# A change to a kernel

A Trainium2 kernel in Tile. Each change is traced through the code before it is run; then its result is given, and at the end why.

## The inputs

From the reference program:

~~~python
kernel_name = 'mk_flamingo_gated_d4_seqx_r8_4cd68b'
~~~

The reference program's inputs, by name, type and shape:

~~~text
x: float32 [16, 128, 128]
ctx_1024: float32 [16, 128, 128]
mask_1x1xSxS2_ik0: int32 [1, 1, 128, 128]
g_xattn: float32 [4]
g_ffn: float32 [4]
L0_ffn_Wr: float32 [128, 8]
L0_ffn_Wg: float32 [8, 128, 256]
L0_ffn_Wu: float32 [8, 128, 256]
L0_ffn_Wd: float32 [8, 256, 128]
L1_xattn_hW: float32 [128, 128]
L1_xattn_hb: float32 [128]
L1_xattn_cW: float32 [128, 128]
L1_xattn_cb: float32 [128]
L1_xattn_qW: float32 [128, 128]
L1_xattn_qb: float32 [128]
L1_xattn_kW: float32 [128, 128]
L1_xattn_kb: float32 [128]
L1_xattn_vW: float32 [128, 128]
L1_xattn_vb: float32 [128]
L1_xattn_oW: float32 [128, 128]
L1_xattn_ob: float32 [128]
L1_ffn_router_w: float32 [16, 128]
L1_ffn_bias: float32 [16]
L1_ffn_gate_w: float32 [16, 128, 128]
L1_ffn_up_w: float32 [16, 128, 128]
L1_ffn_down_w: float32 [16, 128, 128]
L1_ffn_sh_gate_w: float32 [128, 256]
L1_ffn_sh_up_w: float32 [128, 256]
L1_ffn_sh_down_w: float32 [256, 128]
L2_xattn_Wq: float32 [128, 128]
L2_xattn_bq: float32 [128]
L2_xattn_Wk: float32 [128, 128]
L2_xattn_bk: float32 [128]
L2_xattn_Wv: float32 [128, 128]
L2_xattn_bv: float32 [128]
L2_xattn_Wo: float32 [128, 128]
L2_xattn_bo: float32 [128]
L2_ffn_slot_init: float32 [64, 128]
L2_ffn_slot_scale: float32 [64, 1]
L2_ffn_w1: float32 [64, 256]
L2_ffn_b1: float32 [64]
L2_ffn_w2: float32 [64, 64]
L2_ffn_b2: float32 [64]
L2_ffn_gru_wih: float32 [384, 128]
L2_ffn_gru_whh: float32 [384, 128]
L2_ffn_gru_bih: float32 [384]
L2_ffn_gru_bhh: float32 [384]
L2_ffn_wv: float32 [128, 128]
L2_ffn_bv: float32 [128]
L2_ffn_wo: float32 [128, 128]
L2_ffn_bo: float32 [128]
L2_ffn_tau: float32 [1]
L3_xattn_w_q: float32 [128, 128]
L3_xattn_b_q: float32 [128]
L3_xattn_w_k: float32 [128, 128]
L3_xattn_b_k: float32 [128]
L3_xattn_w_v: float32 [128, 128]
L3_xattn_b_v: float32 [128]
L3_xattn_w_o: float32 [128, 128]
L3_xattn_b_o: float32 [128]
L3_ffn_gate_w: float32 [32, 128]
L3_ffn_gate_bias: float32 [32]
L3_ffn_w_gate: float32 [32, 64, 128]
L3_ffn_w_up: float32 [32, 64, 128]
L3_ffn_w_down: float32 [32, 128, 64]
L3_ffn_sh_gate: float32 [128, 128]
L3_ffn_sh_up: float32 [128, 128]
L3_ffn_sh_down: float32 [128, 128]
~~~

## The kernel

This version passes the check below. Parts that the changes do not touch are left out, as marked.

~~~python
from contextlib import ExitStack
import numpy as np
import concourse.bass as bass
import concourse.tile as tile
from concourse import mybir
from concourse._compat import with_exitstack
from concourse.masks import make_identity
F32 = mybir.dt.float32
BF16 = mybir.dt.bfloat16
I32 = mybir.dt.int32
AF = mybir.ActivationFunctionType
ALU = mybir.AluOpType
AX = mybir.AxisListType
P = 128
B = 16
GB = 4
NG = B // GB
GT = GB * P
D = 128
CH = 512
EPS = 1e-5
NH = 16
DK = 8
NSLOT = 64
LOWEST = -3.0e38
BIG = 2.0**100
LAG = 2
VB = 24 + NH * 32
BYE = 1
NT = (NG - BYE) * GB
EXPERTS, CHOSEN = {0: 8, 1: 16}, {0: 2, 1: 4}
NBLK = {i: (CHOSEN[i] * NT * P + EXPERTS[i] * (P - 1)) // P for i in (0, 1)}
COLS = ["hb", "cb", "qb", "kb", "bq2", "bk2", "bq3", "bk3", "ihr", "ihz", "ihn", "hhr", "hhz", "hhn"]
ROWS = [
# ... lines 35 to 37 left out
NROWS = sum(n for _, n in ROWS)
CONSTS = [("hm", 4), ("up", 128), ("lt4", 16), ("lt8", 64), ("lt16", 256)]
NCONSTS = sum(n for _, n in CONSTS)
def offsets(pack):
    at, n = {}, 0
    for name, width in pack:
        at[name] = (n, width)
        n += width
    return at
@with_exitstack
def flamingo(ctx, tc, x_in, ctx_in, mask_in, w1, w2, w3, wslot, wsmall, slots, cols_in, rows_in, consts_in,
             gu0, dn0, gu1, dn1, gu3, dn3, out):
    nc = tc.nc
    PSUM = bass.MemoryType.PSUM
    const = ctx.enter_context(tc.tile_pool(name="const", bufs=1))
    wffn = ctx.enter_context(tc.tile_pool(name="wffn", bufs=1))
    act = ctx.enter_context(tc.tile_pool(name="act", bufs=2))
    work = ctx.enter_context(tc.tile_pool(name="work", bufs=2))
    small = ctx.enter_context(tc.tile_pool(name="small", bufs=2))
    ps_mm = ctx.enter_context(tc.tile_pool(name="ps_mm", bufs=4, space=PSUM))
    ps_x = ctx.enter_context(tc.tile_pool(name="ps_x", bufs=3, space=PSUM))
    ps_acc = ctx.enter_context(tc.tile_pool(name="ps_acc", bufs=1, space=PSUM))
    dram = ctx.enter_context(tc.tile_pool(name="dram", bufs=4, space=bass.MemoryType.DRAM))
    bcast = ctx.enter_context(tc.tile_pool(name="bcast", bufs=6))
    side = ["m"]
    def tag_of(name):
        return name + side[0]
    def bank(name, m=None):
        m = side[0] == "m" if m is None else m
        return (ps_mm if m else ps_x).tile([P, CH], F32, tag="mm" if m else "gu", name=name)
    def mm_tile():
        return bank("mm")
    def tr_tile():
        return bank("tr")
    def acc_tile():
        return ps_acc.tile([P, CH], F32, tag="acc", name="acc") if side[0] != "m" else bank("po")
    def split(ap, n=GB):
        return ap.rearrange("p (t d) -> p t d", t=n)
    def bc(ap, axis, n):
        a = ap.unsqueeze(axis)
        shape = list(a.shape)
        shape[axis] = n
        return a.to_broadcast(shape)
    def mm(o, l, r, start=True, stop=True):
        nc.tensor.matmul(out=o, lhsT=l, rhs=r, start=start, stop=stop)
    def load(name, src, dtype=F32):
        t = const.tile(list(src.shape), dtype, tag=name, name=name)
        nc.sync.dma_start(t[:], src)
        return t
    X, C = [], []
    def load_group(g):
        xg = const.tile([P, GB, D], F32, tag=f"x{g}", name=f"x{g}")
        nc.sync.dma_start(xg[:], x_in[g * GB:(g + 1) * GB].rearrange("b s d -> s b d"))
        X.append(xg)
        cg = act.tile([P, GB, D], F32, tag="oT" if g < 2 else "qT", name="cg")
        nc.sync.dma_start(cg[:], ctx_in[g * GB:(g + 1) * GB].rearrange("b s d -> s b d"))
        C.append(cg)
    def blank(name, shape):
        t = const.tile(shape, F32, tag=name, name=name)
        nc.gpsimd.memset(t[:], 0.0)
        return t
    def weights_by_head(name, src):
        t = blank(name, [P, 4, P])
        for n in range(2):
            for s in range(2):
                o = t[:, 2 * n + s, :].rearrange("p (i x) -> p i x", i=4)
                a = src[:, n * D + 64 * s:n * D + 64 * s + 64].rearrange("p (j i d) -> p j i d", j=2, i=4)
                for j in range(2):
                    nc.sync.dma_start(o[:, :, DK * j:DK * j + DK], a[:, j])
        return t
    wall = wffn.tile([P, 4 * 3 * CH], F32, tag="wall", name="wall")
    def load_ffn(layer):
# ... lines 110 to 112 left out
        if shared:
            t = wffn.tile([P, shared, 3, P], F32, tag="ws", name="ws" + name)
# ... lines 115 to 121 left out
        def load_four(k0):
            e = slice(k0 // n, (k0 + 4) // n)
            for a in range(2):
                nc.sync.dma_start(v[:, e, a], gu[:, (2 * k0 + 4 * a) * P:(2 * k0 + 4 * a + 4) * P]
                                  .rearrange("p (j f) -> p j f", f=n * P))
            nc.sync.dma_start(v[:, e, 2], dn[:, k0:k0 + 4].rearrange("p (j k) d -> p j (k d)", k=n))
# ... lines 128 to 135 left out
    WIDE = {0: 2, 1: 4, 3: 4}
    LOADS = {0: ("0", gu0, dn0, 16, 0), 1: ("1", gu1, dn1, 18, 2), 3: ("3", gu3, dn3, 17, 1)}
    FW = {}
# ... lines 139 to 146 left out
    at = dict(offsets(CONSTS))["up"][0]
# ... lines 148 to 150 left out
    WS = load("wslot", wslot)
    SL = load("slots", slots)
    WO3 = const.tile([P, 2, D], F32, tag="wo3", name="wo3")
    for u in range(2):
        nc.sync.dma_start(WO3[u * P // 2:(u + 1) * P // 2], w3[:, 3 * D:].rearrange("(s p) d -> p s d", s=2))
    ROW, CON = offsets(ROWS), offsets(CONSTS)
    def row(name):
        at, n = ROW[name]
        return rows[:, at:at + n]
    def col(name):
        i = COLS.index(name)
        return cols[:, i:i + 1]
    def con(name):
        at, n = CON[name]
        return consts[:, at:at + n]
    vp = blank("vp", [P, GB, VB])
    xd, yd = [{i: dram.tile([NBLK[i] * P, D], F32, tag=f"{n}{i}", name=f"{n}{i}", bufs=1) for i in (0, 1)}
              for n in ("xd", "yd")]
    def blank_rows(layer, engine):
        zeros, z0 = vp[:].rearrange("p t x -> p (t x)"), xd[layer][:].rearrange("(p r) d -> p (r d)", p=P)
        for i in range(0, NBLK[layer] * D, GB * VB):
            n = min(GB * VB, NBLK[layer] * D - i)
            engine.dma_start(z0[:, i:i + n], zeros[:, :n])
    blank_rows(0, nc.scalar)
    ident = const.tile([P, P], F32, tag="ident", name="ident")
    make_identity(nc, ident)
    tri = const.tile([P, P], F32, tag="tri", name="tri")
# ... lines 178 to 180 left out
    neghalf = const.tile([P, GB], F32, tag="neghalf", name="neghalf")
    nc.gpsimd.memset(neghalf[:], -0.5)
    ones = const.tile([P, P], F32, tag="ones", name="ones")
    nc.gpsimd.memset(ones[:], 1.0)
    counted = work.tile([P, NBLK[1]], I32, tag="rcw", name="counted")
    nc.gpsimd.iota(counted[:], pattern=[[1, NBLK[1]]], base=0, channel_multiplier=0)
    count = const.tile([P, NBLK[1]], F32, tag="count", name="count")
    nc.gpsimd.tensor_copy(count[:], counted[:])
    tgx = const.tile([P, 4], F32, tag="tgx", name="tgx")
    nc.scalar.activation(tgx[:], gates[:, 0:4], AF.Tanh)
    tgf = const.tile([P, 4], F32, tag="tgf", name="tgf")
    nc.scalar.activation(tgf[:], gates[:, 4:8], AF.Tanh)
    def transposed(src, tag, pool, bufs):
        pt = tr_tile()
        for t in range(GB):
            nc.tensor.transpose(pt[:, t * P:(t + 1) * P], src[:, t, :], ident[:])
        o = pool.tile([P, GT], F32, tag=tag, name=tag, bufs=bufs)
        nc.any.tensor_copy(o[:], pt[:])
        return o
    def normed(g, xn=None):
        x = X[g]
        st = small.tile([P, GB, 6], F32, tag=tag_of("st"), name="st")
        mv = small.tile([P, GB, 2], F32, tag=tag_of("mv"), name="mv")
# ... lines 204 to 207 left out
        ve = small.tile([P, GB], F32, tag=tag_of("ve"), name="ve")
        nc.vector.tensor_scalar(ve[:], mv[:, :, 1], EPS, None, ALU.add)
        rs = small.tile([P, GB], F32, tag=tag_of("rs"), name="rs")
        nc.gpsimd.tensor_tensor(rs[:], ve[:], neghalf[:], ALU.pow)
        if xn is None:
            xn = act.tile([P, GB, D], F32, tag=tag_of("xn"), name="xn", bufs=1)
# ... lines 214 to 216 left out
    def normed_T(g):
        xn = normed(g)
        return xn, transposed(xn, tag_of("xnT"), act, 2 if side[0] == "x" else 1)
    def add_gated(g, y, gate):
        nc.vector.scalar_tensor_tensor(X[g][:], y, gate, X[g][:], ALU.mult, ALU.add)
    def add_row(g, r):
        nc.gpsimd.tensor_tensor(X[g][:], X[g][:], bc(r[:], 1, GB), ALU.add)
    def logits_in(p, xnT, w):
        for t in range(GB):
            mm(p[:, t, :], xnT[:, t * P:(t + 1) * P], w)
    def linear_T(w, src, tag, bias, bufs=None):
        p = mm_tile()
        mm(p[:], w, src[:])
        o = act.tile([P, GT], F32, tag=tag, name=tag, bufs=bufs)
        nc.scalar.activation(o[:], p[:], AF.Identity, bias=bias)
        return o
    def keys_by_head(o, w, src, name, s):
        n = o.shape[2]
        p = mm_tile()
        mm(p[:, :n], w, src)
        for j in range(2):
            nc.vector.tensor_scalar(o[:, j, :], p[:, :n], con("hm")[:, j:j + 1], hcol[f"{name}{s}{j}"], ALU.mult, ALU.add)
    def transpose_probs(p, np_, nk):
        pt = split(tr_tile())
        for j in range(4):
            nc.tensor.transpose(pt[:nk, j, :np_], p[:np_, j, :nk], ident[:np_, :np_])
        o = work.tile([P, 4, P], F32, tag="pts", name="pts", bufs=3)
        nc.any.tensor_copy(o[:nk, :, :np_], pt[:nk, :, :np_])
        return o
    def softmax_exp(s, n, scale):
        k = s.shape[2]
        mx = small.tile([P, 4], F32, tag="mx", name="mx")
        nc.vector.tensor_reduce(mx[:, :n], s, AX.X, ALU.max)
        e = work.tile([P, CH], F32, tag="se", name="se")
        e3 = e[:, :n * k].rearrange("p (n k) -> p n k", n=n)
        nc.vector.tensor_tensor(e3, s, bc(mx[:, :n], 2, k), ALU.subtract)
        nc.scalar.activation(e3, e3, AF.Exp, scale=scale)
        return e3
    def earlier_or_greater(v, n, lt, k, tag):
        nt = v.shape[1]
        both = act.tile([P, 2, nt * n * n], F32, tag="rank_in", name="rank_in", bufs=1)
        gt, eq = both[:, 0, :], both[:, 1, :]
        g4 = gt.rearrange("p (t i j) -> p t i j", t=nt, i=n)
        e4 = eq.rearrange("p (t i j) -> p t i j", t=nt, i=n)
# ... lines 261 to 263 left out
        e3 = eq.rearrange("p (t k) -> p t k", t=nt)
        nc.gpsimd.tensor_tensor(e3, e3, bc(lt, 1, nt), ALU.mult)
        nc.gpsimd.tensor_tensor(gt, gt, eq, ALU.add)
        rank = small.tile([P, nt, n], F32, tag="rank", name="rank")
        nc.vector.tensor_reduce(rank[:], g4, AX.X, ALU.add)
        sel = small.tile([P, nt, n], F32, tag=tag_of("sel"), name="sel", bufs=2 if side[0] == "x" else 1)
        nc.vector.tensor_scalar(sel[:], rank[:], float(k), None, ALU.is_lt)
        return sel
    def room(nt, n, k, **kw):
        v = small.tile([P, nt, n + 8 - k], F32, **kw)
        if k < 8:
            nc.gpsimd.memset(v[:, :, n:], -LOWEST)
        return v[:], v[:, :, 0:n]
    def first(v, n, k):
        nt = v.shape[1]
        m8 = small.tile([P, nt, 8], F32, tag=tag_of("m8"), name="m8", bufs=2 if side[0] == "x" else 1)
        rep = small.tile([P, nt, n + 8 - k], F32, tag=tag_of("rep"), name="rep", bufs=2 if side[0] == "x" else 1)
# ... lines 281 to 286 left out
        sel = small.tile([P, nt, n], F32, tag=tag_of("sel"), name="sel", bufs=2 if side[0] == "x" else 1)
        nc.vector.tensor_tensor(sel[:], rep[:, :, 0:n], v[:, :, 0:n], ALU.not_equal)
        return sel, m8
    def logits_of(xnT, w, n):
        p = split(mm_tile()[:, :GB * n])
        logits_in(p, xnT, w)
        return p
    def over_sum(v, n, tag, pool, eps=None, times=None):
        nt = v.shape[1]
        s = small.tile([P, nt], F32, tag=tag_of("sum"), name="sum")
        nc.vector.tensor_reduce(s[:], v[:], AX.X, ALU.add)
        if eps is not None:
            nc.vector.tensor_scalar(s[:], s[:], eps, None, ALU.add)
        r = small.tile([P, nt], F32, tag=tag_of("rsum"), name="rsum")
        nc.vector.reciprocal(r[:], s[:])
        if times is not None:
            nc.vector.tensor_scalar(r[:], r[:], times, None, ALU.mult)
        o = pool.tile([P, nt, n], F32, tag=tag, name=tag, bufs=1 if tag == "combs" else 2)
        nc.vector.tensor_tensor(o[:], v[:], bc(r[:], 2, n), ALU.mult)
        return o
    def softmax_selected(l, top, sel, n, tag):
        e = small.tile([P, l.shape[1], n], F32, tag=tag_of("sme"), name="sme", bufs=2 if side[0] == "x" else 1)
        nc.vector.tensor_tensor(e[:], l, bc(top, 2, n), ALU.subtract)
        nc.scalar.activation(e[:], e[:], AF.Exp)
        nc.vector.tensor_tensor(e[:], e[:], sel[:], ALU.mult)
        return over_sum(e, n, "combs" if side[0] == "s" else "comb", act)
    def grouped_route(p, bias, n, ngrp, top_grp, lt, fill, topk, tag, times):
        nt = p.shape[1]
        sc = small.tile([P, nt, n], F32, tag="sc", name="sc")
        nc.scalar.activation(sc[:], p, AF.Tanh, scale=0.5)
        nc.vector.tensor_scalar(sc[:], sc[:], 0.5, 0.5, ALU.mult, ALU.add)
        s = small.tile([P, nt, n], F32, tag="s", name="s", bufs=1)
        nc.vector.tensor_tensor(s[:], sc[:], bc(bias, 1, nt), ALU.add)
        s3 = s[:].rearrange("p t (g k) -> p (t g) k", g=ngrp)
        pairs = small.tile([P, nt * ngrp, 6], F32, tag="pairs", name="pairs", bufs=1)
# ... lines 322 to 324 left out
        more, gs = room(nt, ngrp, top_grp if ngrp == 8 else 8, tag="gs", name="gs")
        nc.vector.tensor_reduce(gs, pairs[:].rearrange("p (t g) k -> p t g k", t=nt), AX.X, ALU.max)
        gm = first(more, ngrp, top_grp)[0] if ngrp == 8 else earlier_or_greater(gs, ngrp, lt, top_grp, "g" + tag)
        gf = small.tile([P, nt, ngrp], F32, tag="gf", name="gf")
# ... lines 329 to 333 left out
        sel, _ = first(more, n, topk)
        tw = small.tile([P, nt, n], F32, tag="tw", name="tw", bufs=1)
        nc.vector.tensor_tensor(tw[:], sc[:], sel[:], ALU.mult)
        return sel, over_sum(tw, n, "comb", act, eps=1e-20, times=times)
    def spread(comb, ne, width):
        pt = tr_tile()
        for t in range(GB):
            nc.tensor.transpose(pt[:ne, t * P:(t + 1) * P], comb[:, t, :], ident[:])
        cT = work.tile([ne, GT], F32, tag="yT", name="combT", bufs=1)
        nc.any.tensor_copy(cT[:], pt[:ne, :])
        rows_d = dram.tile([ne, GT], F32, tag="combD", name="combD")
        nc.sync.dma_start(rows_d[:], cT[:])
        n = max(P // width, 1)
        by = rows_d[:].rearrange("(e s) t -> s e t", s=n)
        out = []
        for e in range(ne // n):
            cb = bcast.tile([P, GT], F32, tag="cb", name="cb")
            for i in range(n):
                k = P // n
                nc.sync.dma_start(cb[i * k:(i + 1) * k], by[i, e:e + 1].to_broadcast([k, GT]))
            out.append(cb)
        return out
    def in_turn(chain, ins):
        if chain:
            tc.add_manual_dep(ins.ins, chain[-1].name,
                              mybir.DependencyInfo(mybir.DependencyClass.NoSync, mybir.DependencyReason.DATA),
                              reason="in_turn")
        chain[:] = [ins.ins]
    def gated(chain, w, xnT, cb, tanh, banks, vector):
        pg, pu = banks
        in_turn(chain, nc.tensor.matmul(out=pg[:], lhsT=w[:, 0], rhs=xnT[:], start=True, stop=True))
        in_turn(chain, nc.tensor.matmul(out=pu[:], lhsT=w[:, 1], rhs=xnT[:], start=True, stop=True))
        sg = work.tile([P, CH], F32, tag="sg", name="sg", bufs=3)
        h = work.tile([P, CH], F32, tag="h", name="h", bufs=3)
        if tanh:
            nc.scalar.activation(sg[:], pg[:], AF.Tanh, scale=0.5)
            nc.vector.scalar_tensor_tensor(sg[:], sg[:], 1.0, pg[:], ALU.add, ALU.mult)
        else:
            nc.scalar.activation(sg[:], pg[:], AF.Silu)
        if cb is None and tanh:
            nc.vector.scalar_tensor_tensor(h[:], sg[:], 0.5, pu[:], ALU.mult, ALU.mult)
        else:
            nc.vector.tensor_tensor(h[:], sg[:], pu[:], ALU.mult)
        if cb is None:
            return h
        hw = work.tile([P, CH], F32, tag="hT", name="hw", bufs=3)
        (nc.vector if vector else nc.gpsimd).tensor_tensor(hw[:], h[:], cb[:], ALU.mult)
        return hw
    def values(n, h0, nh, src, bias):
        o = vp[:, 0:n, 24:].rearrange("p t (h x) -> p t h x", h=NH)[:, :, h0:h0 + nh, 0:DK]
        shape = dict(t=n, h=nh)
        nc.vector.tensor_tensor(o, src.rearrange("p (t h d) -> p t h d", **shape),
                                bias.rearrange("p (t h d) -> p t h d", **shape), ALU.add)
    def value(rows, t, h):
        at = 24 + 32 * h - DK * (h % 4)
        return vp[rows, t, at:at + 32]
    def maxima(mp, i, src, n, k):
        nc.vector.tensor_reduce(mp[:, 0:n, 32 * i + 16:32 * i + 18], src, AX.X, ALU.max)
    def weighted(chain, heads, r, first, last):
        for po, jj, vcols, pts, rows in heads:
            in_turn(chain, nc.tensor.matmul(out=po[32 * jj:32 * jj + 32, 0, :], lhsT=vcols, rhs=pts, start=first, stop=last,
                                     skip_group_check=True))
        for po, jj, vcols, pts, rows in heads:
            in_turn(chain, nc.tensor.matmul(out=po[32 * jj:32 * jj + 32, 1, :], lhsT=own[rows, r, :], rhs=pts, start=False,
                                     stop=last, skip_group_check=True))
    def over_weights(o, po, n):
        rc = work.tile([P, P], F32, tag="rcw", name="rcw")
        nc.vector.reciprocal(rc[:, :n], po[:, 1, :])
        nc.vector.tensor_tensor(o, po[:, 0, :], rc[:, :n], ALU.mult)
    CT = []
    def linear_attention(g):
        pt = tr_tile()
        for t in range(GB):
            nc.tensor.transpose(pt[:, t * P:(t + 1) * P], C[g][:, t, :], ident[:])
        cT = const.tile([P, GT], F32, tag=f"cT{g}", name=f"cT{g}")
        nc.any.tensor_copy(cT[:], pt[:])
        CT.append(cT)
        xn = normed(g)
        ps = split(mm_tile())
# ... lines 413 to 415 left out
        sm = work.tile([P, GB, P], F32, tag="pts", name="sm", bufs=3)
# ... lines 417 to 420 left out
        y = work.tile([P, GB, D], F32, tag="se", name="y0")
        nc.vector.tensor_tensor(y[:], po, xn[:], ALU.add)
        add_gated(g, y[:], tgx[:, 0:1])
    def weights_0(p):
        nt = p.shape[1]
        more, l = room(nt, 8, 2, tag="l0", name="l0", bufs=1)
        nc.vector.tensor_copy(l, p)
        sel, m8 = first(more, 8, 2)
        return sel, softmax_selected(l, m8[:, :, 0], sel, 8, "0")
    w = lambda W, i: W[:, i * D:(i + 1) * D]
    def attention_1(g):
        _, xnT = normed_T(g)
# ... lines 433 to 440 left out
        v = act.tile([P, GB, D], F32, tag="a3", name="v1")
# ... lines 442 to 452 left out
        aT = act.tile([P, GT], F32, tag="oT", name="aT")
        nc.vector.tensor_tensor(aT[:], po[:], qT[:], ALU.add)
        py = split(mm_tile())
# ... lines 456 to 458 left out
    def weights_1(p):
        return grouped_route(p, row("r1b"), 16, 4, 2, con("lt4"), 1.0, 4, "1", 1.25)
    scale8 = float(np.float32(1.0 / np.sqrt(DK)))
    def attention_2(g):
        _, xnT = normed_T(g)
        add_row(g, ob2)
        qT = act.tile([P, 2, GT], F32, tag="qT", name="qT2")
        kTm = act.tile([P, 2, 2, GT], F32, tag="kTm", name="kTm2", bufs=1)
# ... lines 467 to 476 left out
        oT = act.tile([P, GT], F32, tag="oT", name="oT2")
        for t in range(GB):
# ... lines 479 to 488 left out
            for i in range(4):
                maxima(mp[:, 2 * t:2 * t + 2], i, ps[i][:].rearrange("p (s j k) -> p s j k", s=2, j=2), 2, P)
            pt = tr_tile()
            for s in range(2):
                nc.tensor.transpose(pt[:, s * P:(s + 1) * P], mp[:, 2 * t + s, :], ident[:])
            nc.vector.tensor_tensor(qT[:, :, b], pt[:, 0:2 * P].rearrange("p (s q) -> p s q", s=2), qT[:, :, b], ALU.add)
            ps = [mm_tile() for _ in range(4)]
            for i in range(4):
# ... lines 497 to 504 left out
            po = acc_tile()[:, 0:2 * P].rearrange("p (i q) -> p i q", i=2)
            chain = []
            for i in range(4):
                pts = work.tile([P, 4, P], F32, tag="pts", name="pts", bufs=3)
                nc.scalar.activation(pts[:], split(ps[i]), AF.Exp, scale=scale8)
                weighted(chain, [(po, jj, value(slice(0, P), t, 4 * jj + i), pts[:, jj, :], slice(0, P)) for jj in range(4)],
                         i, i == 0, i == 3)
            over_weights(oT[:, b], po, P)
        py = split(mm_tile())
        for t in range(GB):
            mm(py[:, t, :], oT[:, t * P:(t + 1) * P], w(W2, 1))
        add_gated(g, py, tgx[:, 2:3])
    N4 = GB * NSLOT
    def slots_2(g):
        xn = normed(g)
        add_row(g, obs)
        yield
        xnT = transposed(xn, "xnTs", act, 1)
        yield
        ph = mm_tile()
        mm(ph[:NSLOT, :], w1a, xnT[:])
        hT = act.tile([NSLOT, GT], F32, tag="a3", name="hTs")
# ... lines 527 to 531 left out
        l = small.tile([P, GB, NSLOT], F32, tag="ls", name="ls", bufs=1)
# ... lines 533 to 542 left out
        wg = work.tile([P, 2, N4], F32, tag="se", name="wg")
# ... lines 544 to 547 left out
        yield
        pt = tr_tile()
        for t in range(GB):
            nc.tensor.transpose(pt[:NSLOT, t * P:(t + 1) * P], alpha[:, t, :], ident[:])
        alT = act.tile([NSLOT, GT], F32, tag="a3", name="alT")
        nc.any.tensor_copy(alT[:], pt[:NSLOT, :])
        yield
        prz, pn = tr_tile(), mm_tile()
# ... lines 556 to 558 left out
        rz = work.tile([P, 2 * N4], F32, tag="sm2", name="rz")
# ... lines 560 to 562 left out
        ns = work.tile([P, 2, N4], F32, tag="sm2", name="ns")
# ... lines 564 to 568 left out
        nc.vector.scalar_tensor_tensor(sn, rz[:, N4:], 1.0, sn, ALU.add, ALU.mult)
        nc.gpsimd.tensor_tensor(sn, sn, n, ALU.add)
        yield
        pv = split(mm_tile())
        for t in range(GB):
            mm(pv[:NSLOT, t, :], sn[:, t * NSLOT:(t + 1) * NSLOT], w(WS, 6))
        sv = work.tile([NSLOT, GB, D], F32, tag="se", name="sv")
# ... lines 576 to 581 left out
        oT = act.tile([P, GT], F32, tag="a3", name="oTs")
        nc.any.tensor_copy(oT[:], po[:])
        yield
        py = split(mm_tile())
# ... lines 586 to 589 left out
    HALF = P // 2
    def attention_3(g):
        _, xnT = normed_T(g)
# ... lines 593 to 595 left out
        qT = act.tile([P, 3 * G2], F32, tag="qT", name="qT3")
        qa, qb = qT[:, 0:GT], qT[:, GT:]
        kTm = act.tile([P, 2, 3 * G2], F32, tag="kTm", name="kTm3", bufs=1)
# ... lines 599 to 614 left out
        oa = act.tile([P, 2, P], F32, tag="oT", name="oa3")
        ob = act.tile([P, 2, HALF], F32, tag="a0", name="ob3")
        for p in range(2):
# ... lines 618 to 624 left out
            for i in range(4):
                maxima(mp[:, 2 * p:2 * p + 2], i, ps[i][:].rearrange("p (u j k) -> p u j k", u=2, j=2), 2, P)
            pt = tr_tile()
            for u in range(2):
                nc.tensor.transpose(pt[:, u * P:(u + 1) * P], mp[:, 2 * p + u, :], ident[:])
            pb = slice(2 * p * P, (2 * p + 2) * P)
            nc.vector.tensor_tensor(qa[:, pb], pt[:, 0:2 * P], qa[:, pb], ALU.add)
            ps = [mm_tile() for _ in range(4)]
            for u in range(2):
# ... lines 634 to 641 left out
            for i in range(4):
                pts = work.tile([P, 4, P], F32, tag="pts", name="pts", bufs=3)
# ... lines 644 to 657 left out
        pt = tr_tile()
# ... lines 659 to 671 left out
        chain = []
        for i in range(4):
            pts = work.tile([P, 4, P], F32, tag="pts", name="pts", bufs=3)
# ... lines 675 to 684 left out
        z = act.tile([P, 2, D], F32, tag="a1", name="z3")
        for p in range(2):
            nc.any.tensor_copy(z[:, p, :], pz[p][:, 0:P])
        py = [mm_tile()[:, 0:2 * P].rearrange("p (p2 d) -> p p2 d", p2=2) for _ in range(2)]
        chain = []
# ... lines 690 to 702 left out
    def weights_3(xnT, tanh):
        p = logits_of(xnT, wsm[:, 24:56], 32)
        return grouped_route(p, row("r3b"), 32, 8, 4, con("lt8"), 0.0, 8, "3", 1.25 if tanh else 2.5)
    SHAPE = {0: (8, 256, tgf[:, 0:1]), 1: (16, 128, tgf[:, 1:2]), 3: (32, 64, tgf[:, 3:4])}
    routed = {}
    def with_tanh(layer, g):
        return layer == 1 or layer == 3 and g < NG - 1
    def routing(layer, g):
        xn = normed(g)
        yield
        xnT = transposed(xn, "xnTx", act, 2)
        yield
        comb = weights_0(logits_of(xnT, wsm[:, 0:8], 8))[1] if layer == 0 else weights_1(logits_of(xnT, wsm[:, 8:24], 16))[1] if layer == 1 else weights_3(xnT, with_tanh(layer, g))[1]
        yield
        ne, width, _ = SHAPE[layer]
        routed[layer, g] = xnT, spread(comb, ne, width)
        yield
    places = {}
    turned = {}
    def choose(layer):
        ne, k = EXPERTS[layer], CHOSEN[layer]
        groups = range(BYE, NG)
        if layer == 0:
            xs = act.tile([P, NT, D], F32, tag="kTm", name="xs", bufs=1)
            xs = [xs[:, i * GB:(i + 1) * GB] for i in range(NG - BYE)]
        else:
            xs = []
        for i, g in enumerate(groups):
            if layer == 1:
                xs.append(split(bcast.tile([P, GT], F32, tag="cb", name="xs")[:]))
# ... lines 733 to 735 left out
        for i, g in enumerate(groups):
            turned[g] = xT = transposed(xs[i], "a0" if layer == 0 or i < 2 else "a1", act, None)
            logits_in(p[:, i * GB:(i + 1) * GB], xT, wsm[:, 0:8] if layer == 0 else wsm[:, 8:24])
        yield
        sel, comb = weights_0(p) if layer == 0 else weights_1(p)
        pc = bank("counts")[:, :(NT + 1) * ne].rearrange("p (t e) -> p t e", e=ne)
        chain = []
        in_turn(chain, nc.tensor.matmul(out=pc[:, 0:NT], lhsT=tri[:], rhs=sel[:], start=True, stop=False,
                                        skip_group_check=True))
        for t in range(NT):
            in_turn(chain, nc.tensor.matmul(out=pc[:, t + 1:NT + 1], lhsT=ones[:], rhs=bc(sel[:, t, :], 1, NT - t),
                                            start=False, stop=t == NT - 1, skip_group_check=True))
        yield
        tmp = act.tile([P, 2 * CH], F32, tag="rank_in", name="rank_in", bufs=1)
        used = [0]
        def part(*shape):
            at = used[0]
            used[0] += int(np.prod(shape))
            return tmp[:, at:used[0]].rearrange("p (a b) -> p a b" if len(shape) == 2 else "p (a b c) -> p a b c",
                                                **dict(zip("abc", shape)))
        cmp = part(ne, NT)
        nc.vector.scalar_tensor_tensor(cmp, bc(pc[:, NT, :], 2, NT), 1.0 / P, bc(count[:, 0:NT], 1, ne), ALU.mult, ALU.is_gt)
        nb = small.tile([P, 3, ne], F32, tag="nb", name="nb", bufs=1)
# ... lines 759 to 765 left out
        if k == 2:
            two = small.tile([P, 3, NT], F32, tag="two", name="two", bufs=1)
# ... lines 768 to 771 left out
        else:
            m8 = small.tile([P, NT, 8], F32, tag="m8m", name="m8", bufs=1)
# ... lines 774 to 776 left out
        to = const.tile([P, k, NT], I32, tag=f"to{layer}", name="to")
        nc.vector.tensor_scalar(to[:], its, -1.0, None, ALU.add)
        for t in range(NT):
            for i in range(k):
                apart(f"xd{layer}", nc.gpsimd.indirect_dma_start(
                    out=xd[layer][:], out_offset=bass.IndirectOffsetOnAxis(ap=to[:, i, t:t + 1], axis=0),
                    in_=xs[t // GB][:, t % GB, :], in_offset=None))
            if layer == 1 and t == NT // 2 - 1:
                yield
        yield
        nc.vector.tensor_tensor(nb[:, 2, :], nb[:, 0, :], nb[:, 1, :], ALU.add)
        by = const.tile([P, k, NT], F32, tag=f"by{layer}", name="by")
        eq = [part(NT, ne) for _ in range(2)]
        for i in range(k):
            nc.vector.tensor_tensor(eq[i % 2], v, bc(its[:, i, :], 2, ne), ALU.is_equal)
            nc.vector.tensor_tensor(eq[i % 2], eq[i % 2], comb[:], ALU.mult)
            nc.vector.tensor_reduce(by[:, i, :], eq[i % 2], AX.X, ALU.add)
        nc.vector.tensor_scalar(by[:], by[:], SHAPE[layer][2], None, ALU.mult)
        nblk = NBLK[layer]
        tmp = act.tile([P, 2 * CH], F32, tag="rank_in", name="rank_in", bufs=1)
# ... lines 797 to 804 left out
        whose = small.tile([1, nblk], I32, tag="whose", name="whose", bufs=1)
        of = part(1, nblk)[0:1, 0]
        nc.vector.tensor_reduce(of, le, AX.X, ALU.add)
        nc.vector.tensor_copy(whose[:], of)
        places[layer] = to, by, whose
        yield
    def apart(key, ins):
        tc.declare_no_dep(ins.ins, group=key, reason="rows of their own")
        tc.add_to_no_dep_group(key, ins.ins)
    def blocks(layer):
        _, _, whose_ = places[layer]
        whose = []
        def name_blocks():
            b0 = len(whose)
            _, more = nc.values_load_multi_w_load_instructions(
                whose_[:, b0:min(b0 + 32, nblk)], engines=tuple(getattr(mybir.EngineType, e) for e in ("PE", "Activation", "Pool")),
                min_val=0, max_val=4 * 3 * CH - (6 if layer == 0 else 9) * P,
                skip_runtime_bounds_check_because="sums of one step for each expert before")
            whose.extend(more)
        nblk, xd_, yd_ = NBLK[layer], xd[layer], yd[layer]
        m, nc_ = (2, 2) if layer == 0 else (4, 1)
        chain, behind, outs = [], [], []
        def rows_of(d, b0, n):
            return d[b0 * P:(b0 + n) * P, :].rearrange("(b t) d -> t b d", t=P)
        def down():
            b0, n, h = behind.pop(0)
            acc = split(acc_tile())
            for i in range(n):
                for c in range(nc_):
                    at = (4 + c) * P if layer == 0 else 8 * P
                    in_turn(chain, nc.tensor.matmul(out=acc[:, i, :], lhsT=h[:, (nc_ * i + c) * P:(nc_ * i + c + 1) * P],
                                                    rhs=wall[:, bass.ds(whose[b0 + i] + at, P)],
                                                    start=c == 0, stop=c == nc_ - 1))
            if b0 % 4 == 0:
                outs.append(work.tile([P, 4, D], F32, tag="hT", name="yb", bufs=3))
            nc.any.tensor_copy(outs[-1][:, b0 % 4:b0 % 4 + n, :], acc[:, 0:n, :])
            if b0 % 4 + n == 4 or b0 + n == nblk:
                q, n = b0 // 4 * 4, b0 % 4 + n
                nc.sync.dma_start(rows_of(yd_, q, n), outs.pop()[:, 0:n, :])
        xbs, xTs = {}, {}
        def load_rows(b0):
            if b0 < nblk:
                q = min(4, nblk - b0)
                xbs[b0] = xb = work.tile([P, 4, D], F32, tag="hT", name="xb", bufs=3)
                nc.sync.dma_start(xb[:, 0:q, :], rows_of(xd_, b0, q))
        def turn_rows(b0):
            if b0 < nblk:
                q = min(4, nblk - b0)
                xb, pt = xbs.pop(b0), tr_tile()
                for i in range(q):
                    in_turn(chain, nc.tensor.transpose(pt[:, i * P:(i + 1) * P], xb[:, i, :], ident[:]))
                xTs[b0] = xT = act.tile([P, CH], F32, tag="xnTx", name="xbT", bufs=2)
                nc.any.tensor_copy(xT[:, :q * P], pt[:, :q * P])
        side[0] = "x"
        name_blocks()
        load_rows(0)
        load_rows(4)
        turn_rows(0)
        for b0 in range(0, nblk, m):
            side[0] = "x"
            if b0 + m >= len(whose) and len(whose) < nblk:
                name_blocks()
            n = min(m, nblk - b0)
            xT = xTs[b0 // 4 * 4]
            ws = []
            for i in range(n):
                copy = nc.gpsimd.tensor_copy if i % 2 else nc.scalar.copy
                if layer == 0:
                    wb = bcast.tile([P, CH], F32, tag="cb", name="wb")
                    copy(wb[:], wall[:, bass.ds(whose[b0 + i], CH)])
                    ws.append(wb)
                else:
                    if i % 2 == 0:
                        wb = bcast.tile([P, CH], F32, tag="cb", name="wb")
                    half = wb[:, i % 2 * 2 * P:(i % 2 + 1) * 2 * P]
                    src = wall[:, bass.ds(whose[b0 + i], 2 * CH)].rearrange("p (a f) -> p a f", a=2)
                    copy(half.rearrange("p (a f) -> p a f", a=2), src[:, :, 0:P])
                    ws.append(half)
            pg, pu = bank("pg"), bank("pu")
            for a, p in ((0, pg), (1, pu)):
                for i in range(n):
                    for c in range(nc_):
                        in_turn(chain, nc.tensor.matmul(
                            out=p[:, (nc_ * i + c) * P:(nc_ * i + c + 1) * P],
                            lhsT=ws[i][:, (nc_ * a + c) * P:(nc_ * a + c + 1) * P],
                            rhs=xT[:, (b0 % 4 + i) * P:(b0 % 4 + i + 1) * P], start=True, stop=True))
            sg = work.tile([P, CH], F32, tag="sg", name="sg", bufs=3)
            h = work.tile([P, CH], F32, tag="h", name="h", bufs=3)
            e = nc_ * n * P
            if layer == 0:
                nc.scalar.activation(sg[:, :e], pg[:, :e], AF.Silu)
            else:
                nc.scalar.activation(sg[:, :e], pg[:, :e], AF.Tanh, scale=0.5)
                nc.vector.scalar_tensor_tensor(sg[:, :e], sg[:, :e], 1.0, pg[:, :e], ALU.add, ALU.mult)
            nc.vector.tensor_tensor(h[:, :e], sg[:, :e], pu[:, :e], ALU.mult)
            behind.append((b0, n, h))
            if (b0 + m) % 4 == 0:
                load_rows(b0 + m + 4)
                turn_rows(b0 + m)
            if len(behind) > 1:
                down()
            yield
        side[0] = "x"
        while behind:
            down()
    def fetch(layer, g):
        to, by, _ = places[layer]
        for k in range(CHOSEN[layer]):
            y = act.tile([P, GB, D], F32, tag=("xns", "xnTs")[k % 2], name="y0", bufs=1)
            for t in range(GB):
                i = (g - BYE) * GB + t
                apart(f"y{layer}{g}{k}", nc.gpsimd.indirect_dma_start(
                    out=y[:, t, :], out_offset=None, in_=yd[layer][:],
                    in_offset=bass.IndirectOffsetOnAxis(ap=to[:, k, i:i + 1], axis=0)))
            yield y, by, k
    def fetched(g, y, by, k):
        for t in range(GB):
            i = (g - BYE) * GB + t
            nc.vector.scalar_tensor_tensor(X[g][:, t, :], y[:, t, :], by[:, k, i:i + 1], X[g][:, t, :], ALU.mult,
                                           ALU.add)
    def fetch_all(layer):
        before = None
        for g in range(BYE, NG):
            for got in fetch(layer, g):
                what = None
                if before:
                    fetched(before[0], *before[1])
                    what = before[0] if before[0] != g else None
                before = g, got
                yield what
        fetched(before[0], *before[1])
        yield before[0]
    def experts():
        chain, behind, ends = [], [], []
        def down():
            layer, g, n, w, h, acc, last = behind.pop(0)
            if not acc:
                acc.append(acc_tile())
            in_turn(chain, nc.tensor.matmul(out=acc[0][:], lhsT=w[:, 2], rhs=h[:], start=n == 0, stop=last))
            if last:
                yT = work.tile([P, GT], F32, tag="yT", name="yT", bufs=1)
                nc.any.tensor_copy(yT[:], acc[0][:])
                ends.append((layer, g, yT))
        def end():
            layer, g, yT = ends.pop()
            pt = split(tr_tile())
            for t in range(GB):
                nc.tensor.transpose(pt[:, t, :], yT[:, t * P:(t + 1) * P], ident[:])
            add_gated(g, pt, SHAPE[layer][2])
            if layer == 3:
                nc.sync.dma_start(out[g * GB:(g + 1) * GB].rearrange("b s d -> s b d"), X[g][:])
            return layer, g
        def shown(what):
            side[0] = "m"
            yield what
            side[0] = "x"
        def flush():
            side[0] = "x"
            while behind or ends:
                if ends:
                    yield from shown(end())
                else:
                    down()
        def loaded(layer):
            FW[layer], parts = load_ffn(layer)
            for part in parts:
                part()
        def stream(layer, g, xnT, cbs, steps, some=None, moving=()):
            ne, width, _ = SHAPE[layer]
            acc, fw = [], FW[layer] if some is None else FW[layer][:some]
            for n, (w, k) in enumerate(fw):
                side[0] = "x"
                wide = (layer, g) == (3, NG - 1) and n % 2
                banks = [bank("pg", wide), bank("pu", wide)]
                cb = cbs[k // max(width // P, 1)] if cbs and k * P < ne * width else None
                h = gated(chain, w, xnT, cb, with_tanh(layer, g), banks, n in moving)
                behind.append((layer, g, n, w, h, acc, n == len(fw) - 1))
                if ends:
                    yield from shown(end())
                if len(behind) > LAG:
                    down()
                for side[0], step, what in steps.get(n, ()):
                    done = next(step)
                    what = what(done) if callable(what) else what
                    yield from shown(what)
        def at(steps, side_, gen, ns, what=None):
            for i, n in enumerate(ns):
                steps.setdefault(n, []).append((side_, gen, what if what is None or callable(what) or i == len(ns) - 1 else None))
        steps = {}
        at(steps, "m", choose(0), (0, 1, 2, 4, 6, 8, 13))
        yield from stream(0, 0, *routed.pop((0, 0)), steps, moving=range(8, 16))
        yield from flush()
        nxt = routing(1, 0)
        for n, _ in enumerate(blocks(0)):
            if n in (8, 11, 12, 15):
                side[0] = "x"
                next(nxt)
            side[0] = "m"
        side[0] = "x"
        loaded(1)
        steps, ch = {}, choose(1)
        at(steps, "x", fetch_all(0), RETURN_0, lambda g: g and (0, g))
        at(steps, "m", ch, CHOOSE_1)
        yield from stream(1, 0, *routed.pop((1, 0)), steps, moving=range(18))
        for g in EARLY:
            yield from stream(1, g, turned[g], None, {}, 2)
        yield from flush()
        side[0] = "m"
        for _ in ch:
            pass
        sl = slots_2(0)
        for n, _ in enumerate(blocks(1)):
            side[0] = "s"
            if n in SLOTS_0:
                next(sl)
                yield from shown(("slots", 0) if n == SLOTS_0[-1] else None)
            side[0] = "m"
        back = fetch_all(1)
        side[0] = "x"
        next(back)
        nxt = routing(3, 0)
        for g in range(BYE, NG):
            if g not in EARLY:
                yield from stream(1, g, turned[g], None, {}, 2)
        if len(EARLY) < NG - BYE:
            yield from flush()
        for i in range(4):
            side[0] = "x"
            g = next(back)
            yield from shown(g and (1, g))
            side[0] = "x"
            next(nxt)
        loaded(3)
        for g in range(NG):
            steps = {}
            if g == 0:
                at(steps, "x", back, RETURN_1, lambda g: g and (1, g))
            if g < NG - 1:
                at(steps, "s", slots_2(g + 1), SLOTS, ("slots", g + 1))
                at(steps, "x", routing(3, g + 1), ROUTE_3)
            yield from stream(3, g, *routed.pop((3, g)), steps)
        yield from flush()
    RETURN_0, CHOOSE_1 = (0, 2, 3, 5, 6, 8, 9), (10, 13, 15, 16, 17, 17, 17)
    EARLY = (1, 2)
    SLOTS_0 = range(10)
    RETURN_1 = (0, 2, 3, 5, 6, 8, 9, 11)
    SLOTS, ROUTE_3 = (4, 5, 5, 6, 7, 7, 8, 9, 10, 11), (13, 14, 15, 16)
    stream = experts()
    complete = set()
    def until(*what):
        while what not in complete:
            complete.add(next(stream, what))
    linear_attention(0)
    side[0] = "x"
    for _ in routing(0, 0):
        pass
    side[0] = "m"
    for g in range(1, NG):
        linear_attention(g)
    def gated_row(name, gate):
        t = const.tile([P, D], F32, tag="g" + name, name="g" + name)
        nc.vector.tensor_scalar(t[:], row(name), gate, None, ALU.mult)
        return t
# ... lines 1068 to 1079 left out
    for r in range(4):
        nc.gpsimd.memset(own[:, r, DK * r:DK * r + DK], 1.0)
    perm = work.tile([P, 2, P], F32, tag="pts", name="perm", bufs=3)
    nc.gpsimd.memset(perm[:], 0.0)
    for s in range(2):
        nc.gpsimd.tensor_copy(perm[:, s, :].rearrange("p (i j d) -> p i j d", i=4, j=4)[:, :, 0:2, :],
                              ident[:, 64 * s:64 * s + 64].rearrange("p (j i d) -> p i j d", j=2, i=4))
    less = small.tile([P, 2], F32, tag="mx", name="less")
    nc.vector.tensor_reduce(less[:], ident[:].rearrange("p (i x) -> p x i", i=4)[:, 16:18, :], AX.X, ALU.add)
    at = COLS.index("bq2")
    pp = tr_tile()
    for s in range(2):
        mm(pp[:, 4 * s:4 * s + 4], perm[:, s, :], cols[:, at:at + 4])
    hcols = const.tile([P, 2, 6], F32, tag="hcols", name="hcols")
# ... lines 1094 to 1103 left out
    maskf = const.tile([P, P], F32, tag="maskf", name="maskf")
    nc.vector.tensor_scalar(maskf[:], mask_i[:], 0.0, None, ALU.not_equal)
    some = const.tile([P, 1], F32, tag="some", name="some")
    nc.vector.tensor_reduce(some[:], maskf[:], AX.X, ALU.max)
    anyr = const.tile([P, P], F32, tag="mscale", name="anyr")
    nc.vector.tensor_scalar(anyr[:], ones[:], some[:], None, ALU.mult)
    nc.vector.tensor_scalar(maskf[:], maskf[:], some[:], None, ALU.subtract)
    pp = tr_tile()
    mm(pp[:, 0:P], anyr[:], ident[:])
    someb = const.tile([P, P], F32, tag="mbias", name="someb")
    nc.vector.tensor_copy(someb[:], pp[:, 0:P])
    pp = tr_tile()
    nc.tensor.transpose(pp[:, 0:P], maskf[:], ident[:])
    mbT = const.tile([P, P], BF16, tag="mbT", name="mbT")
    nc.vector.tensor_scalar(mbT[:], pp[:, 0:P], BIG, None, ALU.mult)
    mb = const.tile([P, P], BF16, tag="mb", name="mb")
    nc.vector.tensor_scalar(mb[:], maskf[:], BIG, None, ALU.mult)
    identb = const.tile([P, P], BF16, tag="identb", name="identb")
    nc.vector.tensor_copy(identb[:], ident[:])
    bvr = const.tile([P, GB, D], F32, tag="bvr", name="bvr")
    nc.vector.tensor_copy(bvr[:], bc(row("bv2"), 1, GB))
    bvr = bvr[:].rearrange("p t d -> p (t d)")
    S = const.tile([NSLOT, D], F32, tag="S", name="S")
# ... lines 1127 to 1129 left out
    share = const.tile([NSLOT, 1], F32, tag="share", name="share")
# ... lines 1131 to 1133 left out
    smean = const.tile([P, 1], F32, tag="smean", name="smean")
# ... lines 1135 to 1137 left out
    c1 = const.tile([NSLOT, 1], F32, tag="c1", name="c1")
    nc.vector.tensor_tensor(c1[:], pp[:NSLOT, 0:1], b1, ALU.add)
    pp = tr_tile()
    nc.tensor.transpose(pp[:, :NSLOT], S[:], ident[:NSLOT, :NSLOT])
    hsT = const.tile([P, NSLOT], F32, tag="hsT", name="hsT")
    nc.vector.tensor_copy(hsT[:], pp[:, :NSLOT])
# ... lines 1144 to 1146 left out
    gh = const.tile([P, 3, NSLOT], F32, tag="gh", name="gh")
# ... lines 1148 to 1150 left out
    rtau = const.tile([P, 1], F32, tag="rtau", name="rtau")
# ... lines 1152 to 1155 left out
    hsTh = const.tile([P, NSLOT], F32, tag="hsTh", name="hsTh")
    nc.vector.tensor_scalar(hsTh[:], hsT[:], 0.5, None, ALU.mult)
    bv3r = const.tile([P, GB + 2, 64], F32, tag="bv3r", name="bv3r")
    nc.vector.tensor_copy(bv3r[:, 0:GB], bc(row("bv3")[:, 0:64], 1, GB))
    nc.vector.tensor_copy(bv3r[:, GB:], bc(row("bv3")[:, 64:128], 1, 2))
    bv3r = bv3r[:].rearrange("p t d -> p (t d)")
    for g in range(2, NG):
        until(0, g)
        attention_1(g)
    for g in range(NG):
        until(1, g)
        attention_2(g)
        until("slots", g)
        attention_3(g)
    until(None)
def _arrays(i):
    f = lambda name: np.asarray(i[name])
    cat = lambda parts: np.ascontiguousarray(np.concatenate(parts, axis=1))
    def gate_up(gate, up, more=None):
        parts = []
        for c in range(0, gate.shape[1], CH):
            parts += [gate[:, c:c + CH], up[:, c:c + CH]]
        return cat(parts + list(more or ()))
    def down(*parts):
        a = np.concatenate(parts, axis=0)
        return np.ascontiguousarray(a.reshape(-1, P, D).transpose(1, 0, 2))
# ... lines 1182 to 1203 left out
        at = max((q + 0.5) * 0.5 - 0.5, 0.0)
# ... lines 1205 to 1207 left out
    lt = [np.tile(np.tri(n, k=-1, dtype=np.float32).reshape(1, -1), (P, 1)) for n in (4, 8, 16)]
# ... lines 1209 to 1217 left out
def kernel(**inputs):
# ... lines 1219 to 1222 left out
    for name, a in _arrays(inputs).items():
        arrays[f"in_{name}"] = np.ascontiguousarray(a)
        args.append(nc.dram_tensor(f"in_{name}", a.shape, mybir.dt.from_np(a.dtype), kind="ExternalInput").ap())
# ... lines 1226 to 1228 left out
    o = nc.dram_tensor("out", (B, P, D), F32, kind="ExternalOutput").ap()
# ... lines 1230 to 1234 left out
~~~

## The check

Each version is built for the chip and then run in the instruction-level simulator with its race detector on. The run must end, and the outputs must be finite and agree with the reference within bounds. A version can fail by a data race, a semaphore race, a deadlock, NaN or inf, wrong values, a read of memory that it has not written, or a refusal by the build. The simulator fills memory that was never written with NaN and refuses most reads of bytes that still belong to an earlier tile. Tile gives a tile its slot at its first write; tiles of one tag take their slots in the order in which the code first writes them, while other ready work may be reordered; a deadlock over slots is found when the kernel is built. The race detector takes semaphore waits and drains, with what follows from them, as order. Queue order serves between TensorE's matmuls and transposes, except in the row-tile case below; on another engine it does not order a compute instruction's write after an earlier compute instruction's read, whatever the distance. It also counts as data races, when nothing orders them, two engines on one PSUM bank and 32-partition quadrant, reads included; two matmuls from different row tiles of one tiling mode into one bank and quadrant; and two Pool instructions in which different Q7 cores both read or both write the same 16 partitions, the cores being counted from each operand's start partition. A wait on an engine's compute instruction covers its earlier compute instructions. Most reads of SBUF or PSUM bytes last written under another tensor's name are refused, padding included.

## Change 1, to the kernel above

~~~diff
--- before.py
+++ after.py
@@ -359,6 +359,12 @@
                               mybir.DependencyInfo(mybir.DependencyClass.NoSync, mybir.DependencyReason.DATA),
                               reason="in_turn")
         chain[:] = [ins.ins]
+    latest = {}
+    def behind_of(what, ins):
+        if what in latest:
+            tc.add_manual_dep(ins.ins, latest[what].name,
+                              mybir.DependencyInfo(mybir.DependencyClass.NoSync, mybir.DependencyReason.DATA),
+                              reason="behind")
     def gated(chain, w, xnT, cb, tanh, banks, vector):
         pg, pu = banks
         in_turn(chain, nc.tensor.matmul(out=pg[:], lhsT=w[:, 0], rhs=xnT[:], start=True, stop=True))
@@ -371,9 +377,10 @@
         else:
             nc.scalar.activation(sg[:], pg[:], AF.Silu)
         if cb is None and tanh:
-            nc.vector.scalar_tensor_tensor(h[:], sg[:], 0.5, pu[:], ALU.mult, ALU.mult)
+            ins = nc.vector.scalar_tensor_tensor(h[:], sg[:], 0.5, pu[:], ALU.mult, ALU.mult)
         else:
-            nc.vector.tensor_tensor(h[:], sg[:], pu[:], ALU.mult)
+            ins = nc.vector.tensor_tensor(h[:], sg[:], pu[:], ALU.mult)
+        latest["h"] = ins.ins
         if cb is None:
             return h
         hw = work.tile([P, CH], F32, tag="hT", name="hw", bufs=3)
@@ -509,6 +516,7 @@
                 nc.scalar.activation(pts[:], split(ps[i]), AF.Exp, scale=scale8)
                 weighted(chain, [(po, jj, value(slice(0, P), t, 4 * jj + i), pts[:, jj, :], slice(0, P)) for jj in range(4)],
                          i, i == 0, i == 3)
+            latest["a2"] = chain[-1]
             over_weights(oT[:, b], po, P)
         py = split(mm_tile())
         for t in range(GB):
@@ -852,7 +860,10 @@
                 q = min(4, nblk - b0)
                 xb, pt = xbs.pop(b0), tr_tile()
                 for i in range(q):
-                    in_turn(chain, nc.tensor.transpose(pt[:, i * P:(i + 1) * P], xb[:, i, :], ident[:]))
+                    ins = nc.tensor.transpose(pt[:, i * P:(i + 1) * P], xb[:, i, :], ident[:])
+                    if not chain and layer:
+                        behind_of("a2", ins)
+                    in_turn(chain, ins)
                 xTs[b0] = xT = act.tile([P, CH], F32, tag="xnTx", name="xbT", bufs=2)
                 nc.any.tensor_copy(xT[:, :q * P], pt[:, :q * P])
         side[0] = "x"
@@ -868,7 +879,7 @@
             xT = xTs[b0 // 4 * 4]
             ws = []
             for i in range(n):
-                copy = nc.gpsimd.tensor_copy if i % 2 else nc.scalar.copy
+                copy = nc.gpsimd.tensor_copy if layer or i % 2 else nc.scalar.copy
                 if layer == 0:
                     wb = bcast.tile([P, CH], F32, tag="cb", name="wb")
                     copy(wb[:], wall[:, bass.ds(whose[b0 + i], CH)])
@@ -907,33 +918,45 @@
         side[0] = "x"
         while behind:
             down()
-    def fetch(layer, g):
+    def fetch(layer):
         to, by, _ = places[layer]
-        for k in range(CHOSEN[layer]):
-            y = act.tile([P, GB, D], F32, tag=("xns", "xnTs")[k % 2], name="y0", bufs=1)
+        n = CHOSEN[layer]
+        held = []
+        def add():
+            g, y, k = held.pop(0)
+            for t in range(GB):
+                i = (g - BYE) * GB + t
+                ins = nc.vector.scalar_tensor_tensor(X[g][:, t, :], y[:, t, :], by[:, k, i:i + 1], X[g][:, t, :], ALU.mult,
+                                                     ALU.add)
+                behind_of("h", ins)
+            return g if k == n - 1 else None
+        both = {}
+        def ask_next():
+            g, k = todo.pop(0)
+            if k % 2 == 0:
+                i = (g - BYE) * n + k
+                if i % 4 == 2:
+                    t = act.tile([P, 2, GB, D], F32, tag="rank_in", name="y0", bufs=1)
+                    both["next"] = [t[:, j] for j in range(2)]
+                else:
+                    both["next"] = [act.tile([P, GB, D], F32, tag=tag, name="y0", bufs=1) for tag in ("xns", "xnTs")]
+            y = both["next"][k % 2]
             for t in range(GB):
                 i = (g - BYE) * GB + t
                 apart(f"y{layer}{g}{k}", nc.gpsimd.indirect_dma_start(
                     out=y[:, t, :], out_offset=None, in_=yd[layer][:],
                     in_offset=bass.IndirectOffsetOnAxis(ap=to[:, k, i:i + 1], axis=0)))
-            yield y, by, k
-    def fetched(g, y, by, k):
-        for t in range(GB):
-            i = (g - BYE) * GB + t
-            nc.vector.scalar_tensor_tensor(X[g][:, t, :], y[:, t, :], by[:, k, i:i + 1], X[g][:, t, :], ALU.mult,
-                                           ALU.add)
-    def fetch_all(layer):
-        before = None
-        for g in range(BYE, NG):
-            for got in fetch(layer, g):
-                what = None
-                if before:
-                    fetched(before[0], *before[1])
-                    what = before[0] if before[0] != g else None
-                before = g, got
-                yield what
-        fetched(before[0], *before[1])
-        yield before[0]
+            held.append((g, y, k))
+        todo = [(g, k) for g in range(BYE, NG) for k in range(n)]
+        for _ in range(4):
+            ask_next()
+        yield
+        while held:
+            done = add()
+            if len(held) in (2, 0) and todo:
+                ask_next()
+                ask_next()
+            yield done
     def experts():
         chain, behind, ends = [], [], []
         def down():
@@ -1003,7 +1026,7 @@
         side[0] = "x"
         loaded(1)
         steps, ch = {}, choose(1)
-        at(steps, "x", fetch_all(0), RETURN_0, lambda g: g and (0, g))
+        at(steps, "x", fetch(0), RETURN_0, lambda g: g and (0, g))
         at(steps, "m", ch, CHOOSE_1)
         yield from stream(1, 0, *routed.pop((1, 0)), steps, moving=range(18))
         for g in EARLY:
@@ -1019,7 +1042,7 @@
                 next(sl)
                 yield from shown(("slots", 0) if n == SLOTS_0[-1] else None)
             side[0] = "m"
-        back = fetch_all(1)
+        back = fetch(1)
         side[0] = "x"
         next(back)
         nxt = routing(3, 0)
@@ -1044,10 +1067,10 @@
                 at(steps, "x", routing(3, g + 1), ROUTE_3)
             yield from stream(3, g, *routed.pop((3, g)), steps)
         yield from flush()
-    RETURN_0, CHOOSE_1 = (0, 2, 3, 5, 6, 8, 9), (10, 13, 15, 16, 17, 17, 17)
+    RETURN_0, CHOOSE_1 = (0, 3, 5, 6, 7, 9, 10), (10, 13, 15, 16, 17, 17, 17)
     EARLY = (1, 2)
     SLOTS_0 = range(10)
-    RETURN_1 = (0, 2, 3, 5, 6, 8, 9, 11)
+    RETURN_1 = (0, 1, 2, 3, 5, 6, 8, 9)
     SLOTS, ROUTE_3 = (4, 5, 5, 6, 7, 7, 8, 9, 10, 11), (13, 14, 15, 16)
     stream = experts()
     complete = set()
~~~

### Trace

1. The diff, hunk by hunk.
 - `latest`, `behind_of`: a NoSync edge from a named earlier instruction to a new one.
 - `gated`: records the instruction that writes `h` in `latest["h"]`.
 - `attention_2`: records the last `weighted` matmul in `latest["a2"]`.
 - `turn_rows`: the first transpose of `blocks(1)` gets an edge from `latest["a2"]`.
 - `blocks`: for layer 1 every weight copy goes to Pool, out of SBUF `wall` into SBUF `cb` tiles.
 - `fetch`: one generator. It keeps four gathers held, in tags `xns`, `xnTs` and, for two at once, `rank_in` (all bufs=1). Each add gets an edge from `latest["h"]`.
 - Callers and `RETURN_0`, `RETURN_1`: new places for the steps.

2. Is the Pool copy in `blocks` legal? Its source is `wall`, its destination `wb`, both F32 SBUF, so no PSUM operand reaches Pool. The offset register is loaded for Pool as well (`("PE", "Activation", "Pool")`), and odd `i` already used it. The two halves of `wb` are disjoint columns. This closes.

3. Does `latest["a2"]` point backwards? It is set while `attention_2` is being emitted, and the edge is attached at the first transpose of `blocks(1)`, so its target is earlier in the code. Where the name is absent, `if what in latest` skips the edge. Both instructions are TensorE. `if not chain and layer` keeps it to one edge, and layer 0 has none.

4. `fetch(0)` by hand: n=2, six items (1,0),(1,1),(2,0),(2,1),(3,0),(3,1). The first `next` asks for four: i=0 takes `xns`/`xnTs`, i=2 takes `rank_in`. Add 1 leaves 3 held. Add 2 leaves 2, so (3,0),(3,1) are asked into `xns`/`xnTs`, whose readers, adds 1 and 2, are already emitted. Adds 3 to 6 drain the rest. That is 1+6 = 7 yields against seven entries in `RETURN_0`. Groups finish at adds 2, 4 and 6, at n = 5, 7 and 10.

5. Does `choose(1)`, starting at n=10, meet the last add? `at` inserted the fetch first, so `(0, 3)` is shown before the step of `choose`. `rank_in` is 2·4·128 = 1024 floats per partition, the same as `tmp` of `2 * CH`. Its layer-0 readers are adds 3 and 4 at n=6 and 7, before `choose(1)` asks for `rank_in`. No cycle shows here. `choose` runs with side "m", so `tag_of` does not give it `xns`.

6. `fetch(1)` by hand: n=4, twelve items, numbered 0 to 11. Items 0,1 are in `xns`/`xnTs`, 2,3 in `rank_in`, 4,5 in `xns`/`xnTs`, 6,7 in `rank_in`, 8,9 in `xns`/`xnTs`, 10,11 in `rank_in`. There are 13 yields: one `next(back)`, four in the loop (adds 1 to 4), eight in `RETURN_1`. The counts agree. Each refill comes after the two adds that read the previous tiles of its tags, so within the generator the slots rotate in order.

7. The eight steps fall in `stream(3, 0)`: add 5 at n=0; add 6 at n=1, which then asks items 8 and 9 into `xns` and `xnTs`; add 7 at n=2; add 8 at n=3, which asks 10 and 11; add 9 (reads item 8, `xns`) at n=5; add 10 (reads item 9, `xnTs`) at n=6; add 11 at n=8; add 12 at n=9.

8. Who else uses those tags in that stream? `at(steps, "s", slots_2(g + 1), SLOTS, ...)` runs `slots_2(1)` at n = 4, 5, 5, 6, and so on. At n=4 `xn = normed(g)` takes tag `xns`. At n=5 the second step runs `xnT = transposed(xn, "xnTs", act, 1)`, and the third, also at n=5, runs `ph = mm_tile()` and `mm(ph[:NSLOT, :], w1a, xnT[:])`. Both tags have one slot.

9. Can the `xns` tile of n=4 get its slot? It needs item 8 released, thus add 9, emitted at n=5 and edged behind h(5). h(5) needs pg(5) and pu(5) in tag `gu`. The printed lines of the first slots step take no bank; `normed` is partly left out. Where it takes none, h(5) does not depend on that xn, add 9 can run, and this wait closes, since the scheduler may place add 9 ahead of the norm.

10. Can the `xnTs` tile of n=5 get its slot? Its first write is `nc.any.tensor_copy(o[:], pt[:])`, behind item 9's tile in the same single slot. Item 9 is released only after its reader, add 10. `add` runs at n=6, after `gated` of n=6 has set `latest["h"] = ins.ins`, so `behind_of("h", ins)` puts add 10 behind h(6).

11. Does h(6) depend on that `xnTs` tile? h(6) is `nc.vector.tensor_tensor(h[:], sg[:], pu[:], ALU.mult)` or the scalar form, reading pu(6). For layer 3, g=0, `wide` is false, so pg(6) and pu(6) come from `ps_x`, tag `gu`, bufs=3. With side "s", `bank` also gives `gu` to the slots' `pt` and `ph`. Code order of first writes in `gu` is therefore pt(5), ph(5), pg(6), pu(6). Tiles of one tag are first written in that order, so pg(6) cannot overtake ph.

12. ph is first written by the matmul that reads `xnT`. The loop is closed: xnT's copy waits for the slot of item 9; that waits for add 10; add 10 is scheduled after h(6); h(6) waits for pu(6); pu(6) comes after ph in `gu`; ph reads xnT. Neither timing nor engine choice opens it.

13. Could the edge be looser than that? The order within n=6 settles it: `gated` is called before `for side[0], step, what in steps.get(n, ())`. The target is h(6), not h(5). Without the edge, add 10 would need only y, `by` and X[3], last written by add 9, and could move ahead. In the old code `fetched` had no edge from h. The edge together with gathers held across n=5 makes the cycle.

14. Remaining places. The split of `y` into `t[:, j]` views gives whole [P, GB, D] rows, and each is filled by GB gathers before its add. `apart` keeps a key per layer, group and k. The adds keep their own SBUF operands on VectorE. Lines left out of `slots_2` and `normed` carry none of the links in step 12: `transposed`, the start of `slots_2`, `gated` and `fetch` are printed in full where they matter.

15. Weighing: the edges on `a2`, the Pool copies and layer 0's fetch close. The one fault is the cycle of step 12 through tags `xnTs` and `gu` and the NoSync edge to h(6). It is met while slots are being given out, before any value is computed. The forecast is a deadlock, most likely found when the kernel is built.

Verdict before the run: it deadlocks (chance of passing: 10 in 100).

### Result

The version deadlocked.

~~~text
DeadlockException: Deadlock detected!
Tile gs_8465 (needed by I-8466, InstMemset from kernel.py::275) is waiting for a slot of tag 'gs' (without tag= or offset=, a tile's tag is its name) of pool 'small' (bufs=2); all of that tag's slots are held by gs_6335, gs_7612.
Tile xnTs_5263 (needed by I-5264, BassInstAnyTensorCopy from kernel.py::198) is waiting for a slot of tag 'xnTs' (without tag= or offset=, a tile's tag is its name) of pool 'act' (bufs=1); all of that tag's slots are held by y0_5127.
Tile cb_5067 (needed by I-5068, InstDMACopy from kernel.py::353) is waiting for a slot of tag 'cb' (without tag= or offset=, a tile's tag is its name) of pool 'bcast' (bufs=6); all of that tag's slots are held by cb_5049, cb_5052, cb_5055, cb_5058, cb_5061, cb_5064.
If the tiles on a line above must be live at the same time, raise bufs= for their tag or give some of them another tag.
  line 1253, in kernel: with tile.TileContext(nc) as tc:
~~~

## Trying a fix

Step 12 found it: xnTs_5263, the slots' transposed copy, waits while y0_5127, item 9, holds the only xnTs slot. The cb and gs lines follow from the stalled stream. Add 10 must come before that tile: RETURN_1 can supply this and keep every edge.

~~~diff
--- before.py
+++ after.py
@@ -1071,5 +1071,5 @@
     EARLY = (1, 2)
     SLOTS_0 = range(10)
-    RETURN_1 = (0, 1, 2, 3, 5, 6, 8, 9)
+    RETURN_1 = (0, 1, 2, 3, 4, 4, 8, 9)
     SLOTS, ROUTE_3 = (4, 5, 5, 6, 7, 7, 8, 9, 10, 11), (13, 14, 15, 16)
     stream = experts()
~~~

Adds 9 and 10 now run at n=4, behind h(4), before slots_2(1) takes xns there and xnTs at n=5, because the fetch is inserted first. h(4) needs no later slots tile, so the cycle opens. Eight entries remain. Adds 11 and 12 still hold rank_in until n=9, which no printed line of slots_2 takes. A race or another slot cycle that this stop hid is the remaining risk. Chance of passing: 83 in 100.

The patched version passed the check.

The run confirms that the patch opens the slot cycle; the patched version was not run on a chip. It cures the fault by order: both adds keep an edge, now to h(4), and give up their places behind h(5) and h(6). "Add 10 must come before that tile" is too strong: without its edge, add 10 could stand at n=6. The readings of item 9 and of the `cb` and `gs` lines are likely.

## Why change 1 failed

First writes of one tag keep code order, a rule that the check's description gives. A reader that frees a single slot must therefore not be edged behind work that needs, in another tag, a tile standing after one whose first write needs the tile waiting for that slot. Before the change two things protected these lines: item 7's add came at n=5 ahead of the slots step, with item 9 asked only at n=6, and `fetched` had no edge.

On a chip. The build stops while the instructions are being ordered, so no program exists and nothing reaches a chip.

The trace in hindsight. Step 12 decided it, from the places in steps 7 and 8 and the edge of step 10, and these hold. The message does not print the `gu` link, which stays derived from the code. Step 9 left open whether the `xns` tile gets its slot, resting on `normed`, partly left out; the message lists no waiting `xns` tile, and the patched version puts add 9 ahead of it. The lines of steps 2, 3 and 5 are kept in the patched version, which passed as a whole; no run tested them alone.

To carry over. When a change adds a scheduling edge to the reader that frees a single-slot tile, check whether another stream asks for that slot before the edge's target is emitted, and whether the target needs a bank of a tag in which that stream stands earlier with a tile whose first write waits for that slot.
